# A change to a kernel

A Trainium2 kernel in raw Bass. Each change is traced through the code before it is run; then its result is given, and at the end why.

## The inputs

From the reference program:

~~~python
kernel_name = 'mk_macaron_d1_jaxref_r8_beb9ea'
_drawn_inputs = setup_inputs
def setup_inputs(seed: int=0):
    np.random.seed(seed)
    _w = jnp.asarray
    def _L0_attn_setup():
        import jax, jax.numpy as jnp
        import numpy as np
        D_MODEL = 128
        N_HEAD = 16
        HEAD_DIM = D_MODEL // N_HEAD
        EPS = 1e-06
        B, T = (4, 128)
        def _eml(x, agg, eps=EPS):
            return jnp.log(jnp.abs(x) + eps) - jnp.log(agg + eps)
        def _split_heads(t):
            b, s, _ = t.shape
            return t.reshape(b, s, N_HEAD, HEAD_DIM).transpose(0, 2, 1, 3)
        key = jax.random.key(seed)
        k0, k1, k2, k3 = jax.random.split(key, 4)
        x = jax.random.normal(k0, (B, T, D_MODEL), dtype=jnp.float32)
        bound = 0.1 / np.sqrt(D_MODEL)
        w_qkv = jax.random.uniform(k1, (3 * D_MODEL, D_MODEL), jnp.float32, -bound, bound)
        w_ky = jax.random.uniform(k2, (D_MODEL, D_MODEL), jnp.float32, -bound, bound)
        w_proj = jax.random.uniform(k3, (D_MODEL, D_MODEL), jnp.float32, -bound, bound)
        return {'x': x, 'w_qkv': w_qkv, 'w_ky': w_ky, 'w_proj': w_proj}
    _L0_attn_in = _L0_attn_setup()
    def _L0_ffn_setup():
        import jax, jax.numpy as jnp
        import numpy as np
        S, N, D, F, E = (256, 8, 128, 512, 8)
        STD = 0.02
        key = jax.random.key(seed)
        ks = jax.random.split(key, 5)
        x = jax.random.normal(ks[0], (S, N, D), dtype=jnp.float32)
        Wg = jax.random.normal(ks[1], (E, D), dtype=jnp.float32) * STD
        W1 = jax.random.normal(ks[2], (E, F, D), dtype=jnp.float32) * STD
        b1 = jnp.zeros((E, F), dtype=jnp.float32)
        W2 = jax.random.normal(ks[3], (E, D, F), dtype=jnp.float32) * STD
        b2 = jnp.zeros((E, D), dtype=jnp.float32)
        return {'x': x, 'Wg': Wg, 'W1': W1, 'b1': b1, 'W2': W2, 'b2': b2}
    _L0_ffn_in = _L0_ffn_setup()
    _d = {'L0_attn_x': _L0_attn_in['x'], 'L0_attn_w_qkv': _L0_attn_in['w_qkv'], 'L0_attn_w_ky': _L0_attn_in['w_ky'], 'L0_attn_w_proj': _L0_attn_in['w_proj'], 'L0_ffn_Wg': _L0_ffn_in['Wg'], 'L0_ffn_W1': _L0_ffn_in['W1'], 'L0_ffn_b1': _L0_ffn_in['b1'], 'L0_ffn_W2': _L0_ffn_in['W2'], 'L0_ffn_b2': _L0_ffn_in['b2']}
    _x0 = _d['L0_attn_x']
    _d['L0_attn_x'] = jax.random.normal(jax.random.fold_in(jax.random.key(seed), 1), (4, 512, 128), dtype=_x0.dtype)
    del _x0
    return _d
def setup_inputs(seed=0):
    import zlib
    import numpy as np
    out = dict(_drawn_inputs(seed))
    spreads = {'L0_ffn_b1': (0.0, 0.8), 'L0_ffn_b2': (0.0, 0.457)}
    factors = {'L0_attn_w_qkv': 8.0,
     'L0_attn_w_ky': 8.0,
     'L0_attn_w_proj': 8.0,
     'L0_ffn_Wg': 2.965,
     'L0_ffn_W1': 5.925,
     'L0_ffn_W2': 5.367}
    for name, (base, spread) in spreads.items():
        noise = np.random.default_rng([zlib.crc32(name.encode()), seed]).standard_normal(out[name].shape)
        drawn = base * np.exp(spread * noise) if base else spread * noise
        out[name] = jnp.asarray(drawn.astype(out[name].dtype))
    for name, factor in factors.items():
        out[name] = (out[name] * factor).astype(out[name].dtype)
    return out
~~~

## The kernel

This version passes the check below. Parts that the changes do not touch are left out, as marked.

~~~python
import numpy as np
import concourse.bass as bass
from concourse import mybir
from contextlib import ExitStack
P = 128
NT = 16
NB, TB = 4, 4
SEQ = TB * P
E, F = 8, 512
FC = F // P
W1_W = F + FC
ROW = P + 1
RING = 4
E_ROWS = NT * P + P
SP_SLOTS, ACT_SLOTS = (0, 1, 4, 5), (2, 3, 6, 7)
NS = NT + E - 1
H, HD = 16, 8
HP = H // 2
TERMS = 3
Q_TERMS = (0, 0, 1, 1, 0, 2, 1, 2)
K_TERMS = (0, 1, 0, 1, 2, 0, 2, 1)
PRODUCTS = len(Q_TERMS)
KROWS = HD * PRODUCTS
EXP_AND_LN = 6
EPS = 1e-6
LN_EPS = 1e-5
SCALE = float(1.0 / np.sqrt(HD))
CLIP = 15.0 / SCALE
MASKED = -3.0e4
STEPS = NB * HP
LAG = HP + 4
SEG_J = ((0,), (3, 1), (2,))
SEG_N = (512, 512, 256)
SEG_MASK = (128, 0, 128)
Y_TILES = (((3, 0),), ((2, 0), (0, 384)), ((1, 0),))
Y_N = (512, 512, 256)
Y_MASK = (0, 128, 256)
Y_EXPS = (2, 6, 8)
QUAD = 32
PJ_BANK = (0, 4)
SLOTS = (slice(0, 2), slice(2, 4), slice(4, 6))
TWO_SLOTS = 7
AV_BANK = 6
QV_BANK = (2, 6)
WEIGH_TILES = (0, 1, 3, 2)
AO_COL = 256
J_OFF = {0: 0, 3: 512, 1: 640, 2: 1024}
HEAD_W = 1280
STACK_DMAS = 16 * PRODUCTS
GROUPS = -(-NS // 4)
A_AT = HP - 1
R_AT = A_AT + 1
Q_AT = R_AT + 1
C_AT = LAG + HP - 1
V_AT = C_AT + 1
N_AT = LAG + HP + 1
T_AT = N_AT + 1
P_AT = T_AT + 1
X_AT = P_AT + 1
END_STEP = (NB - 1) * HP + X_AT + 2
LN_PARTS = ((0, 0, 2), (0, 2, 4), (1, 0, 2), (1, 2, 4), (2, 0, 3), (2, 3, 4))
LN_EARLY = (NB - 1) * HP + N_AT
TURN_EARLY = (NB - 1) * HP + P_AT
ROUTE_TILES = (((0, 8), (8, 16)), ((0, 4), (4, 12), (12, 16)))
SCORE_BANKS, RANK_BANKS = (2, 3, 6), (4, 5, 7)
def part_no(r, i):
    return r * len(ROUTE_TILES[0]) + i + 1
def leaving(v):
    return v - 3 if v % 2 == 1 and 0 <= v - 3 < STEPS else None
def fills_before(s):
    return 3 * min(s, STEPS) + 3 * max(0, min(s - LAG, STEPS))
def a_fill(s, g):
    return fills_before(s) + (2 * g + 1 if s >= LAG else g)
def b_fill(v, g):
    return fills_before(v + LAG) + (2 * g if v + LAG < STEPS else g)
def slot(n):
    return n % 2 if n < 3 * TWO_SLOTS else (3 * TWO_SLOTS + 2 - n) % 3
def ao_fill(v):
    return b_fill(v, 2) if v < STEPS else fills_before(v + LAG)
HEADS_IN = {ao_fill(v): leaving(v) + 2 for v in range(STEPS + 3) if leaving(v) is not None}
def build(nc, x_in, wattn_in, wg_in, w1_in, w2_in, b2_in, out):
    f32, bf16, u32, i32 = mybir.dt.float32, mybir.dt.bfloat16, mybir.dt.uint32, mybir.dt.int32
    ALU, ACT, AX = mybir.AluOpType, mybir.ActivationFunctionType, mybir.AxisListType.X
    ds = bass.ds
    ctx = ExitStack()
    with ctx:
        def sb(name, shape, dt=f32):
            return ctx.enter_context(nc.sbuf_tensor(name, shape, dt))
        def sem(name):
            return ctx.enter_context(nc.semaphore(name))
        X = sb("X", [P, NT, P])
# ... lines 92 to 94 left out
        XN2 = R1[:, 0:2048].rearrange("p (n d) -> p n d", n=NT)
        XNT2 = R1[:, 2048:4096]
        REM = R1[:, 4096:5120].rearrange("p (r n) -> p r n", r=2)
        WB = R1[:, 0:5120].rearrange("p (r n) -> p r n", r=2)
        QP3 = R1[:, 5120:5888].bitcast(bf16).rearrange("p (t n) -> p t n", t=TERMS)
        AOT = R1[:, 5888:6400]
        AO = R1[:, 6400:6976].rearrange("p (i h c) -> p i h c", i=TB, h=H)
        NUM = R1[:, 6976:7488].rearrange("p (i h c) -> p i h c", i=TB, h=H)
        OT = R1[:, 7488:8000]
        QREM = OT
# ... lines 105 to 109 left out
        R2B = R2[:, :].bitcast(bf16).rearrange("p (r t n) -> p r t n", r=3, t=TERMS)
        R3 = sb("R3", [P, 24576])
        stacks = R3[:, :].bitcast(bf16).rearrange("p (s q n) -> p s q n", s=3, q=HP)
        QS, YS, KS = stacks[:, 0], stacks[:, 1], stacks[:, 2]
        XS_ROWS = R3[:, 0:NS * ROW].rearrange("p (s d) -> p s d", s=NS)
        XS = XS_ROWS[:, :, 0:P]
        YO = R3[:, 2968:2968 + NS * P].rearrange("p (s d) -> p s d", s=NS)
# ... lines 117 to 119 left out
        Z = R3[:, 15808:15808 + ROW]
        YG = R3[:, 20480:22528].rearrange("p (n d) -> p n d", n=NT)
        HT = R3[:, 8960:9984].rearrange("p (r n) -> p r n", r=2)
        BS = R3[0:TERMS, 9984:10496].bitcast(bf16)
        BL = R3[0:E, 12544:12672]
        BR = R3[0:E, 12672:12800]
        BT = R3[0:E, 13824:14016].bitcast(bf16).rearrange("p (t n) -> p t n", t=TERMS)
        XT = R3[:, 14784:15808].rearrange("p (r n) -> p r n", r=2)
# ... lines 128 to 146 left out
        QT = sb("QT", [P, NT, P])
        VF = sb("V", [P, NT * H * (HD + 1) + QUAD])
        V = VF[:, 0:NT * H * (HD + 1)].rearrange("p (n h c) -> p n h c", n=NT, h=H)
        QPS = sb("QPS", [P, 2, HP, SEQ], bf16)
        QB = QPS[:, :, :, :].rearrange("p r q n -> p (r q n)")[:, 0:2 * TERMS * 2 * SEQ]\
            .rearrange("p (r t n) -> p r t n", r=2, t=TERMS)
        SP3 = (R2B[:, 0], R2B[:, 1], R2B[:, 2], QB[:, 0], QB[:, 1], R2B[:, 0])
        CL3 = sb("CL3", [P, 2, SEQ])
        CL = [CL3] + [R2[:, 1536 + a:1536 + a + 2 * n].rearrange("p (r n) -> p r n", r=2)
                      for a, n in ((0, 4 * P), (8 * P, 2 * P))]
        WA = sb("WA", [P, 5, P])
        WG = sb("WG", [P, E])
# ... lines 159 to 161 left out
        MA = sb("MA", [P, SEQ + P])
        MB = sb("MB", [P, 5 * P], i32)
# ... lines 164 to 177 left out
        PS = ctx.enter_context(nc.psum_tensor("PS", [P, 8, 512], f32))
        xs_d = nc.dram_tensor("xs_d", (E * E_ROWS, ROW), f32, kind="Internal").ap()
        y_d = nc.dram_tensor("y_d", (NT * P + NS * P, P), f32, kind="Internal").ap()
        bs_d = nc.dram_tensor("bias_terms_d", (TERMS, E * P), bf16, kind="Internal").ap()
# ... lines 182 to 201 left out
        s_xnt = sem("xnt_copied")
# ... lines 203 to 221 left out
        s_hi = sem("first_term_ready")
        s_rem = sem("remainder_ready")
        s_lo = sem("terms_ready")
        s_mid = sem("second_term_ready")
        s_stk = [sem(f"stack_{i}_written") for i in range(6)]
        s_qv = sem("qv_done")
        s_qc = sem("q_copied")
        s_vc = sem("v_copied")
        s_pa = sem("ly_ready")
        s_e = sem("exp_summed")
# ... lines 232 to 239 left out
        s_read = sem("score_slots_read")
# ... lines 241 to 256 left out
        s_pr = sem("attn_projected")
        s_out = sem("output_stored")
        aggf = agg[:, :, :, :].rearrange("p i par s -> p (i par s)")
        UNITS = ((0, 0), (1, 0), (2, 0), (0, 1), (1, 1), (2, 1))
        WCOL = (0, 2, 3)
        def weights(v):
            return (WB[:, 0].rearrange("p (r n) -> p r n", r=2), WB[:, 1].rearrange("p (r n) -> p r n", r=2),
                    R2W)[v % 3]
        def stack_rows(t):
            return slice(t, P, PRODUCTS)
        def half(w):
            return slice(w * 2 * SEQ, (w + 1) * 2 * SEQ)
        def spread(a, axis, n):
            shape = list(a.shape)
            shape[axis] = n
            return a.broadcast_to(shape)
        def ckf(b):
            return ck[:, b % 2, :, :].rearrange("p i h -> p (i h)")
        block = ctx.enter_context(nc.Block())
        def rows_of(terms, term):
            return [t for t in range(len(terms)) if terms[t] == term]
        def load_x(engine, r, slots):
# ... lines 279 to 286 left out
        def pad(engine, r, experts):
            engine.wait_ge(s_z, 3 * (r + 1))
            engine.wait_ge(s_cnt, r + 1)
            for e in experts:
                row = engine.value_load(zrow[0:1, e:e + 1], min_val=0, max_val=E * E_ROWS - P)
                engine.dma_start(xs_d[ds(row, P), :], Z).then_inc(s_zd, 16)
        @block.sync
        def _(sp):
# ... lines 295 to 300 left out
            sp.dma_start(W2, w2_in).then_inc(s_w2, 16)
            sp.dma_start(WA[:, :, :], wattn_in).then_inc(s_wa, 16)
            def load_w1(r, s, k):
                e = sp.value_load(emap[0:1, ds(s, 1)], min_val=0, max_val=E - 1)
                sp.wait_ge(s_h, s + (r * NS - RING + 1))
                sp.dma_start(W1[:, k, :], w1_in[ds(e, 1), :, :].rearrange("o p n -> p (o n)"))\
                    .then_inc(s_w1[k], 16)
            def slots(r):
                pad(sp, r, range(0, E // 2))
                sp.wait_ge(s_pos, r + 1)
                load_x(sp, r, SP_SLOTS)
                if r == 0:
                    sp.wait_ge(s_bt, 1)
                    sp.dma_start(bs_d.rearrange("t (e n) -> e t n", e=E), BT).then_inc(s_bd, 16)
                    sp.wait_ge(s_bd, 16)
                    sp.dma_start(BS, bs_d).then_inc(s_bs, 16)
                with sp.Fori(0, NS // RING - 1) as g:
                    for k in range(RING):
                        load_w1(r, g * RING + (RING + k), k)
                done = (NS // RING - 1) * RING
                for k in range(NS % RING):
                    load_w1(r, done + RING + k, k)
                sp.wait_ge(s_yd, 16 * NS * (r + 1))
                for b in range(NB):
                    sp.dma_start(YG[:, b * TB:(b + 1) * TB, :],
                                 y_d[b * SEQ:(b + 1) * SEQ, :].rearrange("(n p) d -> p n d", p=P))\
                        .then_inc(s_yg[b], 16)
            slots(0)
            for u, (which, w) in enumerate(UNITS):
                if u == 2:
                    sp.wait_ge(s_xr, NT)
                dst = (QS, YS, KS)[which]
                for term, ready in enumerate((s_hi, s_mid, s_lo)):
                    sp.wait_ge(ready, 2 * (u + 1))
                    for t in rows_of(K_TERMS if which else Q_TERMS, term):
                        sp.dma_start(dst[stack_rows(t), :, half(w)], SP3[u][:, term, :])\
                            .then_inc(s_stk[u], 16)
            sp.wait_ge(s_stk[3], STACK_DMAS)
            sp.wait_ge(s_stk[4], STACK_DMAS)
            for b in range(NB):
                if b >= 2:
                    sp.wait_ge(s_pb, 6 * HP * (b - 1))
                for term, ready in enumerate((s_qhi, s_qmid, s_qlo)):
                    sp.wait_ge(ready, b + 1)
                    for t in rows_of(Q_TERMS, term):
                        sp.dma_start(QPS[stack_rows(t), b % 2, :, :], QP3[:, term, :])\
                            .then_inc(s_qps, 16)
            sp.wait_ge(s_pb, 6 * STEPS)
            sp.dma_start(BS, bs_d).then_inc(s_bs, 16)
            sp.wait_ge(s_pr, NB)
            sp.dma_start(W2, w2_in).then_inc(s_w2, 16)
            slots(1)
            for b in range(NB):
                sp.wait_ge(s_xr, NT + NB + TB * (b + 1))
                sp.dma_start(out[b * SEQ:(b + 1) * SEQ, :].rearrange("(n p) d -> p n d", p=P),
                             X[:, b * TB:(b + 1) * TB, :]).then_inc(s_out, 16)
            sp.wait_ge(s_out, 16 * NB)
        @block.gpsimd
        def _(pool):
            def token_numbers():
                pool.memset(Z[:, 0:P], 0.0).then_inc(s_z, 1)
                pool.memset(Z[:, P:ROW], float(2 * (NT + NS) * P)).then_inc(s_z, 1)
                pool.iota(XN1_ROWS[:, :, P], [[P, NT]], base=0, channel_multiplier=1,
                          allow_small_or_imprecise_dtypes=True).then_inc(s_z, 1)
# ... lines 365 to 399 left out
            def scatter(r):
                pool.wait_ge(s_z, 3 * (r + 1))
                for i, (n0, n1) in enumerate(ROUTE_TILES[r]):
                    pool.wait_ge(s_row, part_no(r, i))
                    for n in range(n0, n1):
                        pool.indirect_dma_start(xs_d, bass.IndirectOffsetOnAxis(posx[:, n:n + 1], 0),
                                                XN1_ROWS[:, n, :], None).then_inc(s_sct, 16)
                pool.wait_ge(s_pos, r + 1)
                load_x(pool, r, range(len(SP_SLOTS + ACT_SLOTS), NS))
            def scatter_back(r):
                for s in range(NS):
                    if s % 4 == 0:
                        pool.wait_ge(s_dest, r * GROUPS + s // 4 + 1)
                    pool.wait_ge(s_y, r * NS + s + 1)
                    pool.indirect_dma_start(y_d, bass.IndirectOffsetOnAxis(dest[:, s:s + 1], 0),
                                            YO[:, s, :], None).then_inc(s_yd, 16)
            scatter(0)
            scatter_back(0)
            for u in range(len(UNITS)):
                for c in range(2):
                    m = 2 * u + c
                    if m >= 6:
                        pool.wait_ge(s_rem, m + 1)
                        pool.tensor_copy(SP3[u][:, 1, c * SEQ:(c + 1) * SEQ], REM[:, c, :]).then_inc(s_mid, 1)
                    pool.wait_ge(s_mid, m + 1)
                    pool.tensor_tensor(SP3[u][:, 2, c * SEQ:(c + 1) * SEQ], REM[:, c, :],
                                       SP3[u][:, 1, c * SEQ:(c + 1) * SEQ], ALU.subtract)\
                        .then_inc(s_lo, 1)
            done = [0]
            def link(ins):
                done[0] += 1
                ins.then_inc(s_pool, 1)
                pool.wait_ge(s_pool, done[0])
# ... lines 433 to 457 left out
            def key_counts(b):
                pool.wait_ge(s_ck, b + 1)
                if b:
                    pool.wait_ge(s_num, b)
                den = rt[:, 5, :]
                seen_h = spread(seen[:, :].rearrange("p (n o) -> p n o", o=1), 2, H)
                link(pool.tensor_tensor(den.rearrange("p (i h) -> p i h", i=TB), ck[:, b % 2, :, :],
                                        seen_h, ALU.mult))
                pool.tensor_scalar(den, den, EPS, None, ALU.add).then_inc(s_dpre, 1)
            def scaled_q_terms(b):
                pool.wait_ge(s_qrem, b + 1)
                if b:
                    pool.wait_ge(s_qps, STACK_DMAS * b)
                pool.tensor_copy(QP3[:, 1, :], QREM).then_inc(s_qmid, 1)
                pool.wait_ge(s_qmid, b + 1)
                pool.tensor_tensor(QP3[:, 2, :], QREM, QP3[:, 1, :], ALU.subtract).then_inc(s_qlo, 1)
            def normalise(b):
                aof = AO.rearrange("p i h c -> p (i h) c")
                numf = NUM.rearrange("p i h c -> p (i h) c")
                pool.wait_ge(s_vp, b + 1)
                pool.wait_ge(s_ao, HP * (b + 1))
                link(pool.tensor_tensor(numf, numf, aof[:, :, 0:HD], ALU.add))
                pool.wait_ge(s_drec, b + 1)
                pool.tensor_tensor(numf, numf, spread(rt[:, 5, :].rearrange("p (n o) -> p n o", o=1),
                                                      2, HD), ALU.mult).then_inc(s_num, 1)
# ... lines 483 to 493 left out
                        key_counts(b)
                    if at == N_AT:
                        normalise(b)
            pool.wait_ge(s_pa, TB * STEPS)
            token_numbers()
            scatter(1)
            scatter_back(1)
        @block.scalar
        def _(act):
            def tables(number):
                act.add_instruction(mybir.InstLoadActFuncSet(
                    name=nc.get_next_instruction_name(), act_func_set_id=number,
                    engine=mybir.EngineType.Activation, ins=[], outs=[]))
            def deviations(part):
                _, b0, b1 = LN_PARTS[part]
                act.wait_ge(s_var, part + 1)
                act.activation(lnt[:, 1, b0 * TB:b1 * TB], lnt[:, 0, b0 * TB:b1 * TB], ACT.Sqrt)\
                    .then_inc(s_std, 1)
            def copy_xnt(k, b0, b1, xnt):
                for g in range(b0, b1):
                    act.wait_ge(s_tp, NB * k + g + 1)
                    act.activation(xnt[:, g * SEQ:(g + 1) * SEQ], PS[:, g % 2, :], ACT.Copy)\
                        .then_inc(s_xnt, 1)
            def gelu(r, s, k):
                act.wait_ge(s_up, s + (r * NS + 1))
# ... lines 519 to 525 left out
            def ffn(r):
                act.wait_ge(s_sh, part_no(r, len(ROUTE_TILES[r]) - 1))
                act.activation(ex, sh, ACT.Exp).then_inc(s_ex, 1)
                pad(act, r, range(E // 2, E))
                act.wait_ge(s_pos, r + 1)
                if r:
                    act.wait_ge(s_pr, NB)
                for k in range(RING):
                    e = act.value_load(emap[0:1, k:k + 1], min_val=0, max_val=E - 1)
                    act.dma_start(W1[:, k, :], w1_in[ds(e, 1), :, :].rearrange("o p n -> p (o n)"))\
                        .then_inc(s_w1[k], 16)
                load_x(act, r, ACT_SLOTS)
                for k in range(RING):
                    gelu(r, k, k)
                with act.Fori(1, NS // RING) as g:
                    for k in range(RING):
                        gelu(r, g * RING + k, k)
                for s in range(NS // RING * RING, NS):
                    gelu(r, s, s % RING)
# ... lines 545 to 549 left out
            def first_term(m):
                u, c = m // 2, m % 2
                act.wait_ge(s_pj, m + 1)
                if u == 5:
                    act.wait_ge(s_stk[0], STACK_DMAS)
                act.activation(SP3[u][:, 0, c * SEQ:(c + 1) * SEQ], PS[:, PJ_BANK[m // 6] + c, :],
                               ACT.Copy)\
                    .then_inc(s_hi, 1)
            def second_term(m):
                u, c = m // 2, m % 2
                act.wait_ge(s_rem, m + 1)
                act.activation(SP3[u][:, 1, c * SEQ:(c + 1) * SEQ], REM[:, c, :], ACT.Copy)\
                    .then_inc(s_mid, 1)
            def q_rows(t):
                act.wait_ge(s_qv, t + 1)
                act.activation(QT[:, 2 * t:2 * t + 2, :],
                               PS[:, QV_BANK[t // 4] + t % 2, :]
                               .rearrange("p (n c) -> p n c", n=2)[:, :, 0:P],
                               ACT.Copy).then_inc(s_qc, 1)
            deviations(2)
            copy_xnt(1, 0, 2, XNT2)
            for m in range(7):
                if m < 6:
                    first_term(m)
                if m:
                    second_term(m - 1)
            for t in range(4):
                q_rows(t)
            deviations(3)
            copy_xnt(1, 2, 4, XNT2)
            def after(s):
                if s < 6:
                    first_term(6 + s)
                if s < 4:
                    q_rows(4 + s)
                for b in range(NB):
                    if s == b * HP + T_AT:
                        act.wait_ge(s_ot, b + 1)
                        act.wait_ge(s_qlo, min(b + 2, NB))
                        act.activation(OT, PS[:, 7, :], ACT.Copy).then_inc(s_otc, 1)
            def exponentials(s, g):
                act.wait_ge(s_read, a_fill(s, g) + 1)
# ... lines 592 to 597 left out
            def logs(v, part):
                act.wait_ge(s_read, b_fill(v, (0, 2)[part]) + 1)
                w = weights(v)[:, :, (0, SEQ)[part]:(SEQ, HEAD_W)[part]]
                act.activation(w, w, ACT.Ln, bias=1.0, scale=1.0).then_inc(s_ln, 1)
            def av_out(v):
                act.wait_ge(s_av, TB * (v // 2 + 1))
                if v:
                    act.wait_ge(s_aotp, v // 2)
                act.activation(AOT, PS[:, AV_BANK, :], ACT.Copy).then_inc(s_aot, 1)
            tables(EXP_AND_LN)
            for s in range(END_STEP):
# ... lines 609 to 633 left out
        def _(dve):
            done = [0]
            def mark(ins, times=1):
                done[0] += times
                ins.then_inc(s_dve, 1)
            def settle():
                dve.wait_ge(s_dve, done[0])
            def link(ins):
                mark(ins)
                settle()
            def moments(b):
                for n in range(b * TB, (b + 1) * TB):
                    mark(dve.bn_stats(stats[:, n, :], X[:, n, :]))
                settle()
                for n in range(b * TB, (b + 1) * TB):
                    mark(dve.bn_aggr(mv[:, n, :], stats[:, n, :]))
            def layer_norm(part, xn):
                _, b0, b1 = LN_PARTS[part]
                var, std, inv, tmp = (lnt[:, j, b0 * TB:b1 * TB] for j in range(4))
                settle()
                dve.tensor_scalar(var, mv[:, b0 * TB:b1 * TB, 1], LN_EPS, None, ALU.add)\
                    .then_inc(s_var, 1)
                dve.wait_ge(s_std, part + 1)
                link(dve.reciprocal(inv, std))
                link(dve.tensor_tensor(tmp, inv, inv, ALU.mult))
                link(dve.tensor_tensor(tmp, tmp, var, ALU.mult))
                link(dve.tensor_scalar(tmp, tmp, -0.5, 1.5, ALU.mult, ALU.add))
                link(dve.tensor_tensor(inv, inv, tmp, ALU.mult))
                for n in range(b0 * TB, b1 * TB):
                    dve.tensor_scalar(xn[:, n, :], X[:, n, :], mv[:, n, 0:1], lnt[:, 2, n:n + 1],
                                      ALU.subtract, ALU.mult).then_inc(s_xn, 1)
            def over_n(a, k=NT):
                return spread(a.rearrange("p (o e) -> p o e", o=1), 1, k)
            def over_e(a, k=E):
                return spread(a.rearrange("p (n o) -> p n o", o=1), 2, k)
# ... lines 669 to 673 left out
                def of_part(bank):
                    return PS[:, bank, n0 * E:n1 * E].rearrange("p (n e) -> p n e", n=n)
# ... lines 676 to 726 left out
            def slot_out(r, s):
                dve.wait_ge(s_dn, s + (r * NS + 1))
                dve.tensor_copy(YO[:, ds(s, 1), :], PS[:, ds((s & 1) + 6, 1), 0:P]).then_inc(s_y, 1)
# ... lines 730 to 738 left out
            def ffn(r):
                route(r, len(ROUTE_TILES[r]) - 1)
                slot_map(r)
                if r == 0:
                    constants()
                copy_xt(r, 0, 4)
                with dve.Fori(0, GROUPS - 2) as g:
                    copy_xt(r, g + 1, 4)
                    for k in range(4):
                        slot_out(r, g * 4 + k)
                copy_xt(r, GROUPS - 1, NS - 4 * (GROUPS - 1))
                for s in range(4 * (GROUPS - 2), NS):
                    slot_out(r, s)
            def residual(r, b):
                dve.wait_ge(s_yg[b], 16 * (r + 1))
                for n in range(b * TB, (b + 1) * TB):
                    dve.scalar_tensor_tensor(out=X[:, n, :], in0=YG[:, n, :],
                                             scalar=coef[:, n:n + 1], in1=X[:, n, :],
                                             op0=ALU.mult, op1=ALU.add).then_inc(s_xr, 1)
                if r == 0:
                    dve.wait_ge(s_xr, TB * (b + 1))
                    moments(b)
# ... lines 761 to 767 left out
            def remainder(m):
                u, c = m // 2, m % 2
                dve.wait_ge(s_hi, m + 1)
                if m >= 2:
                    dve.wait_ge(s_lo, m - 1)
                dve.tensor_tensor(REM[:, c, :], PS[:, PJ_BANK[m // 6] + c, :], SP3[u][:, 0, c * SEQ:(c + 1) * SEQ],
                                  ALU.subtract).then_inc(s_rem, 1)
            def v_rows(t):
                dve.wait_ge(s_qc, t + 1)
                for k in range(2):
                    dve.tensor_copy(V[:, 2 * t + k, :, 0:HD],
                                    PS[:, QV_BANK[t // 4] + t % 2, k * 2 * P + P:(k + 1) * 2 * P].rearrange(
                                        "p (h c) -> p h c", h=H)).then_inc(s_vc, 1)
            residual(0, 0)
            residual(0, 1)
            layer_norm(2, XN2)
            residual(0, 2)
            remainder(0)
            remainder(1)
            residual(0, 3)
            for m in range(2, 6):
                remainder(m)
            for t in range(4):
                v_rows(t)
            layer_norm(3, XN2)
            def clip_scores(s, g):
                n = Y_N[g]
                dve.wait_ge(s_pa, 6 * s + 2 * (g + 1))
                if s:
                    dve.wait_ge(s_e, 8 * (s - 1) + Y_EXPS[g])
                mask = MA[:, Y_MASK[g]:Y_MASK[g] + n].rearrange("p (o n) -> p o n", o=1)
                dve.scalar_tensor_tensor(
                    out=CL[g][:, :, :], in0=PS[:, SLOTS[slot(a_fill(s, g))], 0:n], scalar=-CLIP,
                    in1=spread(mask, 1, 2), op0=ALU.max, op1=ALU.min).then_inc(s_read, 1)
            def abs_scores(v, g):
                n, at = SEG_N[g], 512 * g
                dve.wait_ge(s_pb, 6 * v + 2 * (g + 1))
                if v == 2 and g == 0:
                    dve.wait_ge(s_stk[2], STACK_DMAS)
                    dve.wait_ge(s_stk[5], STACK_DMAS)
                elif v >= 3:
                    dve.wait_ge(s_av, TB * ((v - 3) // 2) + (1, 3, 4)[g])
                mask = MB[:, SEG_MASK[g]:SEG_MASK[g] + n].rearrange("p (o n) -> p o n", o=1)
# ... lines 811 to 832 left out
            def scaled_q_terms(b):
                dve.wait_ge(s_qt, b + 1)
                if b:
                    dve.wait_ge(s_qps, STACK_DMAS * b)
                dve.tensor_copy(QP3[:, 0, :], PS[:, 7, :]).then_inc(s_qhi, 1)
                dve.wait_ge(s_qhi, b + 1)
                dve.tensor_tensor(QREM, PS[:, 7, :], QP3[:, 0, :], ALU.subtract).then_inc(s_qrem, 1)
            def after(s):
                if 1 <= s < 7:
                    remainder(5 + s)
                if 1 <= s < 5:
                    v_rows(3 + s)
                for b in range(NB):
                    at = s - b * HP
                    if at == R_AT:
                        dve.wait_ge(s_apre, b + 1)
                        dve.reciprocal(rt[:, 0:2, :], rt[:, 0:2, :]).then_inc(s_arec, 1)
                    if at == Q_AT:
                        scaled_q_terms(b)
                    if at == V_AT:
                        v_prefix(b)
                    if at == N_AT:
                        dve.wait_ge(s_dpre, b + 1)
                        dve.wait_ge(s_ao, HP * (b + 1))
                        den = rt[:, 5, :]
                        link(dve.tensor_tensor(den, den, AO.rearrange("p i h c -> p (i h) c")[:, :, HD],
                                               ALU.add))
                        dve.reciprocal(den, den).then_inc(s_drec, 1)
                    if at == X_AT:
                        dve.wait_ge(s_pr, b + 1)
                        xb = X[:, b * TB:(b + 1) * TB, :]
                        dve.tensor_tensor(xb, PS[:, 7, :].rearrange("p (n d) -> p n d", n=TB), xb,
                                          ALU.add).then_inc(s_xr, 1)
                        dve.wait_ge(s_xr, NT + b + 1)
                        moments(b)
            dve.wait_ge(s_stk[1], STACK_DMAS)
            for s in range(END_STEP):
                v = s - LAG
                if v == 0:
                    dve.wait_ge(s_lo, 12)
                for g in range(3):
                    if 0 <= v < STEPS:
# ... lines 875 to 889 left out
        def _(pe):
            def layer_norm(part, xn):
                k, b0, b1 = LN_PARTS[part]
                for g in range(b0, b1):
                    pe.wait_ge(s_xn, NT * k + TB * (g + 1))
                    if g >= 2:
                        pe.wait_ge(s_xnt, NB * k + g - 1)
                    for j in range(TB):
                        last = pe.transpose(PS[:, g % 2, j * P:(j + 1) * P], xn[:, g * TB + j, :],
                                            ident[:, :])
                    last.then_inc(s_tp, 1)
            def gate(r, i, n0, n1):
                for n in range(n0, n1):
                    if n % TB == 0:
                        pe.wait_ge(s_xnt, 2 * NB * r + n // TB + 1)
                    last = pe.matmul(PS[:, SCORE_BANKS[i], n * E:(n + 1) * E], XNT1[:, n * P:(n + 1) * P],
                                     WG[:, :], start=True, stop=True)
                if n1 == ROUTE_TILES[r][i][1]:
                    last.then_inc(s_sc, 1)
            def ranks(r, i):
                n0, n1 = ROUTE_TILES[r][i]
                end = n1 + (n1 == NT)
                pe.wait_ge(s_oh, part_no(r, i))
                pe.matmul(PS[:, RANK_BANKS[i], n0 * E:end * E], utri[:, :], oh[:, n0:end, :],
                          start=True, stop=False)
                for n in range(end - 1):
                    first = max(n + 1, n0)
                    last = pe.matmul(PS[:, RANK_BANKS[i], first * E:end * E], onesb[:, :],
                                     spread(oh[:, n:n + 1, :], 1, end - first), start=False,
                                     stop=n == end - 2)
                last.then_inc(s_rk, 1)
# ... lines 921 to 953 left out
            def ring_uses(k):
                return len(range(k, NS, RING))
            def ffn(r):
                gate(r, len(ROUTE_TILES[r]) - 1, *ROUTE_TILES[r][-1])
                ranks(r, len(ROUTE_TILES[r]) - 1)
                pe.wait_ge(s_pos, r + 1)
                slot_transposes(r, 0)
                for s in range(NS + 1):
                    if s < NS:
                        up(r, s)
                        if s % 4 == 1 and s // 4 + 1 < GROUPS:
                            slot_transposes(r, s // 4 + 1)
                    if s == 1:
                        pe.wait_ge(s_w2, 16 * (r + 1))
                    if s >= 1:
                        down(r, s - 1)
# ... lines 970 to 974 left out
            ranks(0, 0)
            ffn(0)
            def project(m):
                which, w = UNITS[m // 2]
                if m >= 2:
                    pe.wait_ge(s_hi, m - 1)
                    pe.wait_ge(s_rem, m - 1)
                at = w * 2 * SEQ + (m % 2) * SEQ
                pe.matmul(PS[:, PJ_BANK[m // 6] + m % 2, :], WA[:, WCOL[which], :], XNT2[:, at:at + SEQ],
                          start=True, stop=True).then_inc(s_pj, 1)
            def q_v_rows(t):
                if t >= 2:
                    pe.wait_ge(s_qc, t - 1)
                    pe.wait_ge(s_vc, 2 * (t - 1))
                for k in range(2):
                    n = 2 * t + k
                    last = pe.matmul(PS[:, QV_BANK[t // 4] + t % 2, k * 2 * P:(k + 1) * 2 * P],
                                     XNT2[:, n * P:(n + 1) * P], WA[:, 0:2, :], start=True, stop=True)
                last.then_inc(s_qv, 1)
            pe.wait_ge(s_wa, 16)
            layer_norm(2, XN2)
            pe.wait_ge(s_xnt, NB + 2)
            for m in range(6):
                project(m)
            for t in range(4):
                q_v_rows(t)
            pe.wait_ge(s_hi, 6)
            pe.wait_ge(s_rem, 6)
            layer_norm(3, XN2)
            pe.wait_ge(s_xnt, 2 * NB)
            def slot_free(n):
                if n == 3 * TWO_SLOTS:
                    pe.wait_ge(s_hi, 12)
                    pe.wait_ge(s_rem, 12)
                elif n >= 2:
                    pe.wait_ge(s_read, n - (1 if n < 3 * TWO_SLOTS else 2))
                    if n - 3 in HEADS_IN:
                        pe.wait_ge(s_ao, HEADS_IN[n - 3])
# ... lines 1013 to 1037 left out
            def weigh(v, piece):
                j = WEIGH_TILES[piece]
                pe.wait_ge(s_ln, 2 * v + (3 if piece == 0 else 4))
                if piece == 0 and v:
                    pe.wait_ge(s_aot, v // 2)
# ... lines 1043 to 1070 left out
                if shift == TB - 1:
                    last.then_inc(s_cv, 1)
            def after(s):
                if s < 6:
                    project(6 + s)
                if s < 4:
                    q_v_rows(4 + s)
                if s == 6:
                    pe.wait_ge(s_rem, 12)
                    pe.wait_ge(s_qc, NT // 2)
                    pe.wait_ge(s_vc, NT)
                for b in range(NB):
                    at = s - b * HP
                    if at == Q_AT:
                        pe.wait_ge(s_qsc, TB * (b + 1))
                        if b >= 2:
                            pe.wait_ge(s_xr, NT + b - 1)
                        for i in range(TB):
                            last = pe.transpose(PS[:, 7, i * P:(i + 1) * P], QT[:, b * TB + i, :],
                                                ident[:, :])
                        last.then_inc(s_qt, 1)
                    if at == T_AT:
                        pe.wait_ge(s_num, b + 1)
                        for i in range(TB):
                            last = pe.transpose(PS[:, 7, i * P:(i + 1) * P],
                                                NUM[:, i, :, :].rearrange("p h c -> p (h c)"), ident[:, :])
                        last.then_inc(s_ot, 1)
                    if at == P_AT:
                        pe.wait_ge(s_otc, b + 1)
                        for i in range(TB):
                            last = pe.matmul(PS[:, 7, i * P:(i + 1) * P], OT[:, i * P:(i + 1) * P],
                                             WA[:, 4, :], start=True, stop=True)
                        last.then_inc(s_pr, 1)
            pe.wait_ge(s_qc, 4)
            pe.wait_ge(s_vc, 8)
            for s in range(END_STEP):
                v = s - LAG
                for u, (which, w) in enumerate(UNITS):
                    if (v if which == 2 else s) == w * 2 * HP:
                        pe.wait_ge(s_stk[u], STACK_DMAS)
                if 0 <= v < STEPS and v % HP == 0:
                    pe.wait_ge(s_qps, STACK_DMAS * (v // HP + 1))
                for g in range(3):
                    if g == 2 and leaving(v) is not None:
# ... lines 1115 to 1146 left out
def kernel(L0_attn_x, L0_attn_w_qkv, L0_attn_w_ky, L0_attn_w_proj, L0_ffn_Wg, L0_ffn_W1, L0_ffn_b1,
# ... lines 1148 to 1150 left out
    def c(a):
        return np.ascontiguousarray(a)
    wq, wk, wv = np.split(np.asarray(L0_attn_w_qkv), 3, axis=0)
    def by_channel(w):
        return np.transpose(np.asarray(w).reshape(HP, 2, HD, P), (1, 2, 0, 3)).reshape(P, P).T
    def by_head(w):
        return np.transpose(np.asarray(w).reshape(HP, 2, HD, P), (1, 0, 2, 3)).reshape(P, P).T
# ... lines 1158 to 1169 left out
    args = [nc.dram_tensor(n, a.shape, mybir.dt.from_np(a.dtype), kind="ExternalInput").ap()
            for n, a in arrays.items()]
    out = nc.dram_tensor("out", (NT * P, P), mybir.dt.float32, kind="ExternalOutput").ap()
# ... lines 1173 to 1176 left out
~~~

## The check

Each version is built for the chip and then run in the instruction-level simulator with its race detector on. The run must end, and the outputs must be finite and agree with the reference within bounds. A version can fail by a data race, a semaphore race, a deadlock, NaN or inf, wrong values, a read of memory that it has not written, or a refusal by the build. The simulator fills memory that was never written with NaN and refuses most reads of bytes that still belong to an earlier tile. The race detector takes semaphore waits and drains, with what follows from them, as order. Queue order serves between TensorE's matmuls and transposes, except in the row-tile case below; on another engine it does not order a compute instruction's write after an earlier compute instruction's read, whatever the distance. It also counts as data races, when nothing orders them, two engines on one PSUM bank and 32-partition quadrant, reads included; two matmuls from different row tiles of one tiling mode into one bank and quadrant; and two Pool instructions in which different Q7 cores both read or both write the same 16 partitions, the cores being counted from each operand's start partition. A wait on an engine's compute instruction covers its earlier compute instructions. Most reads of SBUF or PSUM bytes last written under another tensor's name are refused, padding included.

## Change 1, to the kernel above

~~~diff
--- before.py
+++ after.py
@@ -37,11 +37,11 @@
 Y_MASK = (0, 128, 256)
 Y_EXPS = (2, 6, 8)
 QUAD = 32
-PJ_BANK = (0, 4)
+PJ_BANK = 4
 SLOTS = (slice(0, 2), slice(2, 4), slice(4, 6))
-TWO_SLOTS = 7
+TWO_SLOTS = LAG
 AV_BANK = 6
-QV_BANK = (2, 6)
+QV_BANK = 6
 WEIGH_TILES = (0, 1, 3, 2)
 AO_COL = 256
 J_OFF = {0: 0, 3: 512, 1: 640, 2: 1024}
@@ -58,7 +58,10 @@
 P_AT = T_AT + 1
 X_AT = P_AT + 1
 END_STEP = (NB - 1) * HP + X_AT + 2
-LN_PARTS = ((0, 0, 2), (0, 2, 4), (1, 0, 2), (1, 2, 4), (2, 0, 3), (2, 3, 4))
+LN_PARTS = ((0, 0, 2), (0, 2, 4), (1, 0, 1), (1, 1, 4), (2, 0, 3), (2, 3, 4))
+PROJECTIONS = ((0, 0), (1, 0), (0, 1), (1, 1), (2, 0), (2, 1), (0, 2), (0, 3), (1, 2), (1, 3), (2, 2), (2, 3))
+STACKS = ((0, 1), (1, 2), (2, 3), (3, 4), (4, 6), (6, 8), (8, 10), (10, 12))
+FIRST_PROJECTIONS = 2
 LN_EARLY = (NB - 1) * HP + N_AT
 TURN_EARLY = (NB - 1) * HP + P_AT
 ROUTE_TILES = (((0, 8), (8, 16)), ((0, 4), (4, 12), (12, 16)))
@@ -150,7 +153,7 @@
         QPS = sb("QPS", [P, 2, HP, SEQ], bf16)
         QB = QPS[:, :, :, :].rearrange("p r q n -> p (r q n)")[:, 0:2 * TERMS * 2 * SEQ]\
             .rearrange("p (r t n) -> p r t n", r=2, t=TERMS)
-        SP3 = (R2B[:, 0], R2B[:, 1], R2B[:, 2], QB[:, 0], QB[:, 1], R2B[:, 0])
+        SP3 = (R2B[:, 1], R2B[:, 0], R2B[:, 2], QB[:, 0], QB[:, 1], R2B[:, 0])
         CL3 = sb("CL3", [P, 2, SEQ])
         CL = [CL3] + [R2[:, 1536 + a:1536 + a + 2 * n].rearrange("p (r n) -> p r n", r=2)
                       for a, n in ((0, 4 * P), (8 * P, 2 * P))]
@@ -223,7 +226,7 @@
         s_rem = sem("remainder_ready")
         s_lo = sem("terms_ready")
         s_mid = sem("second_term_ready")
-        s_stk = [sem(f"stack_{i}_written") for i in range(6)]
+        s_stk = [sem(f"stack_{i}_written") for i in range(len(STACKS))]
         s_qv = sem("qv_done")
         s_qc = sem("q_copied")
         s_vc = sem("v_copied")
@@ -257,15 +260,12 @@
         s_pr = sem("attn_projected")
         s_out = sem("output_stored")
         aggf = agg[:, :, :, :].rearrange("p i par s -> p (i par s)")
-        UNITS = ((0, 0), (1, 0), (2, 0), (0, 1), (1, 1), (2, 1))
         WCOL = (0, 2, 3)
         def weights(v):
             return (WB[:, 0].rearrange("p (r n) -> p r n", r=2), WB[:, 1].rearrange("p (r n) -> p r n", r=2),
                     R2W)[v % 3]
         def stack_rows(t):
             return slice(t, P, PRODUCTS)
-        def half(w):
-            return slice(w * 2 * SEQ, (w + 1) * 2 * SEQ)
         def spread(a, axis, n):
             shape = list(a.shape)
             shape[axis] = n
@@ -326,18 +326,22 @@
                                  y_d[b * SEQ:(b + 1) * SEQ, :].rearrange("(n p) d -> p n d", p=P))\
                         .then_inc(s_yg[b], 16)
             slots(0)
-            for u, (which, w) in enumerate(UNITS):
-                if u == 2:
+            def stack(i):
+                m0, m1 = STACKS[i]
+                which, b0 = PROJECTIONS[m0]
+                if which == 2:
                     sp.wait_ge(s_xr, NT)
                 dst = (QS, YS, KS)[which]
                 for term, ready in enumerate((s_hi, s_mid, s_lo)):
-                    sp.wait_ge(ready, 2 * (u + 1))
+                    sp.wait_ge(ready, m1)
                     for t in rows_of(K_TERMS if which else Q_TERMS, term):
-                        sp.dma_start(dst[stack_rows(t), :, half(w)], SP3[u][:, term, :])\
-                            .then_inc(s_stk[u], 16)
-            sp.wait_ge(s_stk[3], STACK_DMAS)
-            sp.wait_ge(s_stk[4], STACK_DMAS)
-            for b in range(NB):
+                        sp.dma_start(dst[stack_rows(t), :, b0 * SEQ:(b0 + m1 - m0) * SEQ],
+                                     SP3[m0 // 2][:, term, m0 % 2 * SEQ:(m0 % 2 + m1 - m0) * SEQ])\
+                            .then_inc(s_stk[i], 16)
+            def scaled_q_stack(b):
+                if b == 0:
+                    sp.wait_ge(s_stk[5], STACK_DMAS)
+                    sp.wait_ge(s_stk[6], STACK_DMAS)
                 if b >= 2:
                     sp.wait_ge(s_pb, 6 * HP * (b - 1))
                 for term, ready in enumerate((s_qhi, s_qmid, s_qlo)):
@@ -345,6 +349,12 @@
                     for t in rows_of(Q_TERMS, term):
                         sp.dma_start(QPS[stack_rows(t), b % 2, :, :], QP3[:, term, :])\
                             .then_inc(s_qps, 16)
+            for i in range(len(STACKS) - 1):
+                stack(i)
+            scaled_q_stack(0)
+            stack(len(STACKS) - 1)
+            for b in range(1, NB):
+                scaled_q_stack(b)
             sp.wait_ge(s_pb, 6 * STEPS)
             sp.dma_start(BS, bs_d).then_inc(s_bs, 16)
             sp.wait_ge(s_pr, NB)
@@ -415,16 +425,15 @@
                                             YO[:, s, :], None).then_inc(s_yd, 16)
             scatter(0)
             scatter_back(0)
-            for u in range(len(UNITS)):
-                for c in range(2):
-                    m = 2 * u + c
-                    if m >= 6:
-                        pool.wait_ge(s_rem, m + 1)
-                        pool.tensor_copy(SP3[u][:, 1, c * SEQ:(c + 1) * SEQ], REM[:, c, :]).then_inc(s_mid, 1)
-                    pool.wait_ge(s_mid, m + 1)
-                    pool.tensor_tensor(SP3[u][:, 2, c * SEQ:(c + 1) * SEQ], REM[:, c, :],
-                                       SP3[u][:, 1, c * SEQ:(c + 1) * SEQ], ALU.subtract)\
-                        .then_inc(s_lo, 1)
+            def last_terms(m):
+                mid, lo = (SP3[m // 2][:, term, m % 2 * SEQ:(m % 2 + 1) * SEQ] for term in (1, 2))
+                if m >= FIRST_PROJECTIONS:
+                    pool.wait_ge(s_rem, m + 1)
+                    pool.tensor_copy(mid, REM[:, m % 2, :]).then_inc(s_mid, 1)
+                pool.wait_ge(s_mid, m + 1)
+                pool.tensor_tensor(lo, REM[:, m % 2, :], mid, ALU.subtract).then_inc(s_lo, 1)
+            for m in range(FIRST_PROJECTIONS):
+                last_terms(m)
             done = [0]
             def link(ins):
                 done[0] += 1
@@ -494,6 +503,9 @@
                         key_counts(b)
                     if at == N_AT:
                         normalise(b)
+                m = s - 1 + FIRST_PROJECTIONS
+                if s and m < len(PROJECTIONS):
+                    last_terms(m)
             pool.wait_ge(s_pa, TB * STEPS)
             token_numbers()
             scatter(1)
@@ -551,9 +563,9 @@
                 u, c = m // 2, m % 2
                 act.wait_ge(s_pj, m + 1)
                 if u == 5:
-                    act.wait_ge(s_stk[0], STACK_DMAS)
-                act.activation(SP3[u][:, 0, c * SEQ:(c + 1) * SEQ], PS[:, PJ_BANK[m // 6] + c, :],
-                               ACT.Copy)\
+                    act.wait_ge(s_stk[2], STACK_DMAS)
+                    act.wait_ge(s_stk[3], STACK_DMAS)
+                act.activation(SP3[u][:, 0, c * SEQ:(c + 1) * SEQ], PS[:, PJ_BANK + c, :], ACT.Copy)\
                     .then_inc(s_hi, 1)
             def second_term(m):
                 u, c = m // 2, m % 2
@@ -563,25 +575,22 @@
             def q_rows(t):
                 act.wait_ge(s_qv, t + 1)
                 act.activation(QT[:, 2 * t:2 * t + 2, :],
-                               PS[:, QV_BANK[t // 4] + t % 2, :]
+                               PS[:, QV_BANK + t % 2, :]
                                .rearrange("p (n c) -> p n c", n=2)[:, :, 0:P],
                                ACT.Copy).then_inc(s_qc, 1)
             deviations(2)
-            copy_xnt(1, 0, 2, XNT2)
-            for m in range(7):
-                if m < 6:
-                    first_term(m)
-                if m:
-                    second_term(m - 1)
-            for t in range(4):
-                q_rows(t)
+            copy_xnt(1, 0, 1, XNT2)
+            for m in range(FIRST_PROJECTIONS):
+                first_term(m)
+            for m in range(FIRST_PROJECTIONS):
+                second_term(m)
             deviations(3)
-            copy_xnt(1, 2, 4, XNT2)
+            copy_xnt(1, 1, 4, XNT2)
             def after(s):
-                if s < 6:
-                    first_term(6 + s)
-                if s < 4:
-                    q_rows(4 + s)
+                if s + FIRST_PROJECTIONS < len(PROJECTIONS):
+                    first_term(s + FIRST_PROJECTIONS)
+                if s < NT // 2:
+                    q_rows(s)
                 for b in range(NB):
                     if s == b * HP + T_AT:
                         act.wait_ge(s_ot, b + 1)
@@ -770,25 +779,21 @@
                 dve.wait_ge(s_hi, m + 1)
                 if m >= 2:
                     dve.wait_ge(s_lo, m - 1)
-                dve.tensor_tensor(REM[:, c, :], PS[:, PJ_BANK[m // 6] + c, :], SP3[u][:, 0, c * SEQ:(c + 1) * SEQ],
+                dve.tensor_tensor(REM[:, c, :], PS[:, PJ_BANK + c, :], SP3[u][:, 0, c * SEQ:(c + 1) * SEQ],
                                   ALU.subtract).then_inc(s_rem, 1)
             def v_rows(t):
                 dve.wait_ge(s_qc, t + 1)
                 for k in range(2):
                     dve.tensor_copy(V[:, 2 * t + k, :, 0:HD],
-                                    PS[:, QV_BANK[t // 4] + t % 2, k * 2 * P + P:(k + 1) * 2 * P].rearrange(
+                                    PS[:, QV_BANK + t % 2, k * 2 * P + P:(k + 1) * 2 * P].rearrange(
                                         "p (h c) -> p h c", h=H)).then_inc(s_vc, 1)
             residual(0, 0)
+            layer_norm(2, XN2)
             residual(0, 1)
-            layer_norm(2, XN2)
+            for m in range(FIRST_PROJECTIONS):
+                remainder(m)
             residual(0, 2)
-            remainder(0)
-            remainder(1)
             residual(0, 3)
-            for m in range(2, 6):
-                remainder(m)
-            for t in range(4):
-                v_rows(t)
             layer_norm(3, XN2)
             def clip_scores(s, g):
                 n = Y_N[g]
@@ -803,8 +808,8 @@
                 n, at = SEG_N[g], 512 * g
                 dve.wait_ge(s_pb, 6 * v + 2 * (g + 1))
                 if v == 2 and g == 0:
-                    dve.wait_ge(s_stk[2], STACK_DMAS)
-                    dve.wait_ge(s_stk[5], STACK_DMAS)
+                    dve.wait_ge(s_stk[4], STACK_DMAS)
+                    dve.wait_ge(s_stk[7], STACK_DMAS)
                 elif v >= 3:
                     dve.wait_ge(s_av, TB * ((v - 3) // 2) + (1, 3, 4)[g])
                 mask = MB[:, SEG_MASK[g]:SEG_MASK[g] + n].rearrange("p (o n) -> p o n", o=1)
@@ -838,10 +843,11 @@
                 dve.wait_ge(s_qhi, b + 1)
                 dve.tensor_tensor(QREM, PS[:, 7, :], QP3[:, 0, :], ALU.subtract).then_inc(s_qrem, 1)
             def after(s):
-                if 1 <= s < 7:
-                    remainder(5 + s)
-                if 1 <= s < 5:
-                    v_rows(3 + s)
+                m = s - 1 + FIRST_PROJECTIONS
+                if s and m < len(PROJECTIONS):
+                    remainder(m)
+                if 1 <= s <= NT // 2:
+                    v_rows(s - 1)
                 for b in range(NB):
                     at = s - b * HP
                     if at == R_AT:
@@ -865,6 +871,7 @@
                                           ALU.add).then_inc(s_xr, 1)
                         dve.wait_ge(s_xr, NT + b + 1)
                         moments(b)
+            dve.wait_ge(s_stk[0], STACK_DMAS)
             dve.wait_ge(s_stk[1], STACK_DMAS)
             for s in range(END_STEP):
                 v = s - LAG
@@ -975,12 +982,11 @@
             ranks(0, 0)
             ffn(0)
             def project(m):
-                which, w = UNITS[m // 2]
+                which, b = PROJECTIONS[m]
                 if m >= 2:
                     pe.wait_ge(s_hi, m - 1)
                     pe.wait_ge(s_rem, m - 1)
-                at = w * 2 * SEQ + (m % 2) * SEQ
-                pe.matmul(PS[:, PJ_BANK[m // 6] + m % 2, :], WA[:, WCOL[which], :], XNT2[:, at:at + SEQ],
+                pe.matmul(PS[:, PJ_BANK + m % 2, :], WA[:, WCOL[which], :], XNT2[:, b * SEQ:(b + 1) * SEQ],
                           start=True, stop=True).then_inc(s_pj, 1)
             def q_v_rows(t):
                 if t >= 2:
@@ -988,18 +994,14 @@
                     pe.wait_ge(s_vc, 2 * (t - 1))
                 for k in range(2):
                     n = 2 * t + k
-                    last = pe.matmul(PS[:, QV_BANK[t // 4] + t % 2, k * 2 * P:(k + 1) * 2 * P],
+                    last = pe.matmul(PS[:, QV_BANK + t % 2, k * 2 * P:(k + 1) * 2 * P],
                                      XNT2[:, n * P:(n + 1) * P], WA[:, 0:2, :], start=True, stop=True)
                 last.then_inc(s_qv, 1)
             pe.wait_ge(s_wa, 16)
             layer_norm(2, XN2)
-            pe.wait_ge(s_xnt, NB + 2)
-            for m in range(6):
+            pe.wait_ge(s_xnt, NB + 1)
+            for m in range(FIRST_PROJECTIONS):
                 project(m)
-            for t in range(4):
-                q_v_rows(t)
-            pe.wait_ge(s_hi, 6)
-            pe.wait_ge(s_rem, 6)
             layer_norm(3, XN2)
             pe.wait_ge(s_xnt, 2 * NB)
             def slot_free(n):
@@ -1071,12 +1073,11 @@
                 if shift == TB - 1:
                     last.then_inc(s_cv, 1)
             def after(s):
-                if s < 6:
-                    project(6 + s)
-                if s < 4:
-                    q_v_rows(4 + s)
-                if s == 6:
-                    pe.wait_ge(s_rem, 12)
+                if s + FIRST_PROJECTIONS < len(PROJECTIONS):
+                    project(s + FIRST_PROJECTIONS)
+                if s < NT // 2:
+                    q_v_rows(s)
+                if s == NT // 2:
                     pe.wait_ge(s_qc, NT // 2)
                     pe.wait_ge(s_vc, NT)
                 for b in range(NB):
@@ -1101,13 +1102,12 @@
                             last = pe.matmul(PS[:, 7, i * P:(i + 1) * P], OT[:, i * P:(i + 1) * P],
                                              WA[:, 4, :], start=True, stop=True)
                         last.then_inc(s_pr, 1)
-            pe.wait_ge(s_qc, 4)
-            pe.wait_ge(s_vc, 8)
             for s in range(END_STEP):
                 v = s - LAG
-                for u, (which, w) in enumerate(UNITS):
-                    if (v if which == 2 else s) == w * 2 * HP:
-                        pe.wait_ge(s_stk[u], STACK_DMAS)
+                for i, (m0, _) in enumerate(STACKS):
+                    which, b = PROJECTIONS[m0]
+                    if (v if which == 2 else s) == b * HP:
+                        pe.wait_ge(s_stk[i], STACK_DMAS)
                 if 0 <= v < STEPS and v % HP == 0:
                     pe.wait_ge(s_qps, STACK_DMAS * (v // HP + 1))
                 for g in range(3):
~~~

### Trace

1. The diff, in order.
- `PJ_BANK` becomes 4 and `QV_BANK` 6. `TWO_SLOTS` goes from 7 to `LAG` = HP + 4 = 12.
- `LN_PARTS` splits block 1 as (0,1),(1,4). `PROJECTIONS`, `STACKS` (8) and `FIRST_PROJECTIONS` = 2 are new.
- `SP3` swaps its first two regions. `s_stk` has 8 members. `UNITS` and `half` go.
- SP: `stack(i)`, `scaled_q_stack(b)`. Pool: `last_terms(m)` spread over steps.
- ACT and DVE: two projections first, the other ten and all eight q/v row pairs inside `after(s)`. The `s_stk` indices in waits change.
- PE: `project` and `q_v_rows` move to `after(s)`. The `s_rem` 12 wait at step 6 and the `s_qc` 4, `s_vc` 8 waits go; the q/v wait moves to step 8.

2. Does the first stretch run? DVE: `residual(0, 0)`, then `layer_norm(2, XN2)` with g=0, giving `s_xn` 20. PE waits for 16+4=20 and transposes into bank 0. ACT copies, `s_xnt` = 5, and PE waits for NB+1=5. Projections 0 and 1 go to banks 4 and 5. ACT makes both first terms, DVE the remainders after `residual(0, 1)`, ACT the second terms, Pool the thirds. Each part waits on an earlier one. Part 3 then has g=1..3: g=2 waits `s_xnt` 5, g=3 waits 6. The chain advances.

3. Could `s_mid` be met by different increments? ACT gives 1 and 2. Pool waits `s_mid` 2 in `last_terms(1)` before its own increment 3 for m=2. That wait orders ACT's increments first, so no mixture.

4. Are the SP3 regions reused safely? R2B part r is 1536 fp32 words. `CL` 1 and 2 take R2 words 1536..3071, which is R2B[:,1], unit 0 (projections 0 and 1). DVE waits `s_stk[0]` and `s_stk[1]` before step 0, and both stacks read just that unit. Unit 5 reuses R2B[:,0], unit 1, projections 2 and 3, whose stacks are 2 and 3; ACT waits on both at u == 5. Units 3 and 4 live in QPS; `scaled_q_stack(0)` waits stacks 5 and 6, (6,8) and (8,10). R2W at v=2 waits stacks 4 and 7, units 2 and 5. All four reuses are closed by full 16-per-DMA counts, as the Trainium skill's page "DMA: Bandwidth & Descriptors" requires.

5. Does REM or XNT2 get overwritten by WB? `abs_scores(0)` is at s=12. DVE waits `s_lo` 12 there; Pool's m=11 is at s=10. XNT2's last PE readers are `q_v_rows(7)` at s=7 and `project(11)` at s=9, before the `s_pb` increments of v=0 for which DVE waits. Closed.

6. Does any engine wait forever? PE at s=0 needs stacks 0 and 1, from projections 0 and 1. At s=8 it needs stacks 2 and 3, projections 2 and 3, issued after s=0 and 1. At s=12 it needs stack 4 (projections 4, 5) and `s_qps` 128. SP gets there after stack 6, projections 8 and 9 of s=6 and 7, and the scaled terms at s=9. Stack 7 needs projections 10 and 11, issued at s=8 and 9, for v=16. PE's wait at s=8 needs `v_rows(7)`, in DVE's `after(8)`, which needs only fills of step 8. No cycle shows.

7. Score slots with `TWO_SLOTS` = 12. `slot(n)` is `n % 2` for n < 36, then `(38 - n) % 3`. Banks are 2·slot and 2·slot+1.
- n=33: slot 1. n=34: slot 0. n=35: slot 1 (banks 2,3).
- n=36: (38-36)%3 = 2, banks 4,5.
- n=37: (38-37)%3 = 1, banks 2,3.
- n=38: slot 0. n=39: slot 2. n=40: slot 1.

8. Who fills them? `fills_before(12)` = 36. `b_fill(0, 0)` = 36; `a_fill(12, 0)` = 36 + 1 = 37. Fill 35 is `a_fill(11, 2)`, read on DVE by `clip_scores(11, 2)`, which raises `s_read` to 36. Steps below 12 have three fills each, so 35 is the last of them.

9. Does `slot_free` hold fill 37 until fill 35 is read? The line is `pe.wait_ge(s_read, n - (1 if n < 3 * TWO_SLOTS else 2))`. For n=37 this is `s_read` ≥ 35, covering reads of fills 0..34 only. The previous user of slot 1 is 35, needing 36. Missing by one. For n=38 the wait is 36 and the previous user 34: fine. For n=39 the wait is 37, and 36 was the last user of slot 2: fine.

10. Was that so with 7? There n=21 took (23-21)%3 = 2 and n=22 slot 1, last used by 19, with wait 20; n=23 took slot 0, last used by 20, with wait 21. The odd count of fills, 21, made the rotation match. With 36 the final two-slot fill lies in slot 1, the very slot the rotation takes second. The new constant breaks the parity.

11. Does another PE wait cover `clip_scores(11, 2)` before fill 37? Fill 35 waited `s_read` 34. Fill 36 waits `s_hi` 12 and `s_rem` 12; remainder 11 is in DVE's `after(10)`, before step 11. Stack 4 depends on projections 4 and 5. `s_qps` 128 depends on DVE's `after(9)`. PE's `after(11)` prints nothing active: Q_AT is 9 and T_AT is 22. `HEADS_IN` has no key 34, since its keys belong to v ≥ 3. `scores_a`, `scores_b` and part of the step loop are left out; nothing printed there supplies the order.

12. What follows? PE writes banks 2,3 while DVE may still read fill 35 there. DVE's `clip_scores(11, 2)` also waits `s_e` 8·10+8 = 88, so it can lag PE. The skill's page "PSUM — Partial Sum Buffer" says that the hardware does not arbitrate two engines on one bank and quadrant, so nothing else holds the write back.

13. The q/v rows now use banks 6 and 7 through s=7, with their wait moved to s=8, past `A_AT` = 7. Part of PE's step loop is left out, so its banks cannot be judged.

14. Weighing: start-up, term buffers and stacks close. The handover to three slots leaves fill 37 unordered after the read of fill 35, with no printed wait to cover it. The forecast is a data race in PSUM banks 2 and 3 at step 12, before any value is compared.

Verdict before the run: it fails with a data race (chance of passing: 6 in 100).

### Result

The version failed with a data race.

~~~text
PsumBankConflict: PSUM bank conflict (core 0): PE WRITE(PS) and the earlier DVE READ(PS) both use PSUM bank 2, partitions 0-31, and nothing orders them: the earlier instruction is DVE instruction #286 and engine PE is only synchronized with DVE instructions through #285.
Prior Instruction I-3476 : DVE TensorScalarPtr wait:S[exp_summed]>=88 out=[dt.float32@R2_set+2560:[[4608, 128], [1, 512]]] in=[dt.float32@PS_set+1024:[[4096, 128], [512, 2], [1, 256]], -42.42640687119285, dt.float32@MA_set+256:[[640, 128], [0, 2], [1, 256]]] op0=AluOpType.max reverse0=False op1=AluOpType.min reverse1=False apply_transpose=False is_tensor_scalar_addr=False is_scalar_tensor_tensor=True is_tensor_tensor_scan=False negate_second_output=False  update:S[score_slots_read]++1
Current Instruction I-6013 :  PE Matmult wait:S[score_slots_read]>=35 out=[dt.float32@PS_set+1024:[[4096, 128], [1, 512]]] in=[dt.bfloat16@R3_set+25088:[[49152, 64], [1, 512]], dt.bfloat16@R3_set+9088:[[49152, 64], [1, 128]]] start_tensor_calc=True stop_tensor_calc=True tile_size=(64, 128) tile_position=(0, 0)  update:S[ly_ready]++1
~~~

## Trying a fix

Step 9 found it. PE's I-6013 is fill 37: it waits `score_slots_read` >= 35 and writes bank 2. DVE's I-3476, #286, waits `exp_summed` >= 88 and reads fill 35 there. A repair needs count 36 before fill 37; extending the two-slot wait by that fill leaves every later slot and wait alone.

~~~diff
--- before.py
+++ after.py
@@ -1010,5 +1010,5 @@
                     pe.wait_ge(s_rem, 12)
                 elif n >= 2:
-                    pe.wait_ge(s_read, n - (1 if n < 3 * TWO_SLOTS else 2))
+                    pe.wait_ge(s_read, n - (1 if n < 3 * TWO_SLOTS + 2 else 2))
                     if n - 3 in HEADS_IN:
                         pe.wait_ge(s_ao, HEADS_IN[n - 3])
~~~

Fill 37 now waits for 36 reads, so `clip_scores(11, 2)` has finished with slot 1. Fill 36 takes its own branch, and fill 38 still waits for 36. No cycle arises: the added read needs fill 35 and the exponentials of step 10, none of which needs fill 37. PE reached step 12 before the message, which speaks for the q/v banks. The remaining risk is a fault hidden later, in the heads or in left-out lines. Chance of passing: 88 in 100.

The patched version passed the check.

The run confirms that one more counted read before fill 37 closes the race; the patched version was not run on a chip. The patch cures the fault: PE now waits for the last reader of the slot that it refills. Count 36 is needed before fill 37 only while that fill keeps slot 1, a condition that the try left out. The other place to mend is the rotation in `slot`: it could hand fill 37 the slot of fill 34, for which count 35 is enough, and fill 38 that of fill 35, for which it already waits for 36.

## Why change 1 failed

The deciding rule is that two engines must not be unordered on one PSUM bank and quadrant; it stands in the check and in the Trainium skill's page "PSUM — Partial Sum Buffer". Before the change the odd switch point protected these lines, since every fill's wait covered its slot's last reader. By that page an overlap on a chip raises an error and can corrupt the read. Not run on a chip.

The trace in hindsight. The forecast was right. Steps 9, 10 and 12 hold and decided it. Steps 11 and 13 touched left-out lines (`scores_a`, `scores_b`, the step loop) and said so. The message settles step 11, since PE was ordered with DVE only through #285. The patched version changes only the wait in `slot_free`, so under this check its pass also settles the start-up order, the term-buffer reuse and the doubt over banks 6 and 7 in step 13.

To carry over. When the point moves at which a rotation passes from two buffers to three, list the slot and last user of the first few fills on each side, and compare each with the count its wait demands. A formula that suited an odd switch point can be one short at an even one.
